# Graph network over sorted edges: message maxima, linear layers and layer norms

A Trainium2 kernel in raw Bass, and a series of changes to it. Each change is traced through the code, then its result is given.

The kernel runs three rounds over 100000 edges padded to 128 partitions of 784 steps, taken in 49 turns of 16. In each round the gpsimd queue gathers table rows into `gath`, the tensor queue sums pairs of steps into the four banks of `edge_ps`, and the vector queue keeps a running maximum per destination in `hist`, which the sync queue stores to `runs`. Runs that cross partitions are then joined through `side_ps`, and each node's maximum is added into `hv_sb`. Node tiles follow in seven groups of seven: `turn` transposes them through `side_ps`, `multiply` writes `edge_ps`, and the scalar queue copies both out in `turn_out` and `stage` (in round 2 the vector queue reads the products in place of `stage`), with layer norm in rounds 0 and 2. The engines are ordered only by explicit semaphores, several of which start at a nonzero value that stands for free buffers.

## The inputs

The reference program's inputs, by name, type and shape:

~~~text
x: float32 [6250, 256]
src: int32 [100000]
dst: int32 [100000]
edge_attr_64: float32 [100000, 64]
L0_gnn_theta_w: float32 [256, 256]
L0_gnn_theta_b: float32 [256]
L0_gnn_phi_w: float32 [256, 256]
L0_gnn_phi_b: float32 [256]
L1_gnn_W_in: float32 [256, 256]
L1_gnn_b_in: float32 [256]
L1_gnn_W_u0: float32 [320, 256]
L1_gnn_b_u0: float32 [256]
L1_gnn_W_u1: float32 [320, 256]
L1_gnn_b_u1: float32 [256]
L1_gnn_W_ro: float32 [256, 256]
L1_gnn_b_ro: float32 [256]
~~~

## The kernel

This version passes the check below.

~~~python
import concourse.bass as bass
from concourse import mybir
from concourse.alu_op_type import AluOpType as ALU
from contextlib import ExitStack
P = 128
NODES, EDGES, D, ED = 6250, 100000, 256, 64
KH = D // P
BODY = 16
TURNS = -(-EDGES // (P * BODY))
STEPS = TURNS * BODY
SLOTS = P * STEPS
CH = 4
NCH = BODY // CH
PAIRS = BODY // 2
BANKS = 4
HALF = BODY // 2
TILES = -(-NODES // P)
GT = 7
GROUPS = TILES // GT
NPAD = TILES * P
ROUNDS = 3
EPS = 1e-5
LOWEST = -3.0e38
FAR = 1 << 20
NONE_LOW, NONE_ZERO, SPARE = SLOTS, SLOTS + 1, SLOTS + 2
QSTEPS = 12
NORM_STEPS = 3 * GT + 2
CONV, IN, NEXT0, NEXT1, OUT = range(5)
assert GROUPS * GT == TILES and TURNS == TILES
def gnn_kernel(nc, a):
    f32, bf16, i32 = mybir.dt.float32, mybir.dt.bfloat16, mybir.dt.int32
    ACT = mybir.ActivationFunctionType
    tables = [nc.dram_tensor(f"table{r}", [NPAD, D], f32, kind="Internal").ap() for r in range(ROUNDS)]
    runs = nc.dram_tensor("runs", [SPARE + P, D], f32, kind="Internal").ap()
    runs_by_part = runs[0:SLOTS, :].rearrange("(p t) f -> p t f", p=P)
    x1T = nc.dram_tensor("x1T", [P, TILES * D], f32, kind="Internal").ap()
    halves = lambda w: w.rearrange("(h k) o -> k h o", h=KH)
    ctx = ExitStack()
    with ctx:
        def sb(name, shape, dt=f32):
            return ctx.enter_context(nc.sbuf_tensor(name, shape, dt))
        def sem(name):
            return ctx.enter_context(nc.semaphore(name))
        x_sb = sb("x_sb", [P, TILES, D])
        hv_sb = sb("hv_sb", [P, TILES, D])
        gath = sb("gath", [P, BODY, D])
        hist = sb("hist", [P, BODY, D])
        he_sb = sb("he_sb", [P, NCH, CH // 2 * P])
        src_sb = sb("src_sb", [P, STEPS], i32)
        dst_i = sb("dst_i", [P, STEPS], i32)
        dst_f = sb("dst_f", [P, STEPS + 1])
        keep = sb("keep", [P, STEPS])
        lift = sb("lift", [P, STEPS])
        idx_ring = sb("idx_ring", [P, BODY], i32)
        end_low = sb("end_low", [P, TILES], i32)
        end_zero = sb("end_zero", [P, TILES], i32)
        fix_from = sb("fix_from", [P, 1], i32)
        fix_to = sb("fix_to", [P, 1], i32)
        fix_rows = sb("fix_rows", [P, D])
        fix_T = sb("fix_T", [P, KH, P])
        lastrow = sb("lastrow", [P, P])
        lastrow_i = sb("lastrow_i", [P, P], i32)
        joins = sb("joins", [P, P])
        joins_lift = sb("joins_lift", [P, P])
        w_theta = sb("w_theta", [P, KH, D])
        w_phi = sb("w_phi", [P, KH, D])
        w_diff = sb("w_diff", [P, KH, D])
        w_in = sb("w_in", [P, KH, D])
        w_inT = sb("w_inT", [P, KH, D])
        w_n0 = sb("w_n0", [P, KH, D])
        w_in_n0 = sb("w_in_n0", [P, KH, D])
        w_n1 = sb("w_n1", [P, KH, D])
        w_ro = sb("w_ro", [P, KH, D])
        w_e = [sb(f"w_e{r}", [P, 2 * D]) for r in range(2)]
        b_in_col = sb("b_in_col", [P, KH])
        b_in_cols = sb("b_in_cols", [P, KH, P])
        b_full = sb("b_full", [P, 5, D])
        b_add = sb("b_add", [P, D])
        b_parts = sb("b_parts", [P, 5, D], bf16)
        rest = sb("rest", [P, 5, D])
        part = [sb(f"part{n}", [P, 5, D], bf16) for n in range(3)]
        row_is = sb("row_is", [P, 3])
        ones_bf = sb("ones_bf", [P, P], bf16)
        none_rows = sb("none_rows", [1, 2 * D])
        ident = sb("ident", [P, P])
        col_no = sb("col_no", [P, P])
        part_no = sb("part_no", [P, 1])
        node_no = sb("node_no", [P, 1])
        bounds = sb("bounds", [P, 2])
        next_i = sb("next_i", [P, 2], i32)
        next_f = sb("next_f", [P, 2])
        onehot = sb("onehot", [P, P])
        above = sb("above", [P, P])
        junk = sb("junk", [P, STEPS])
        counts = sb("counts", [P, 3])
        found = sb("found", [P, 4])
        at_end = sb("at_end", [P, 4])
        back_T = sb("back_T", [P, D])
        stats = sb("stats", [P, GT, nc.vector.BN_STATS_DIM])
        mv = sb("mv", [P, GT, nc.vector.BN_AGGR_DIM])
        std = sb("std", [P, GT])
        rstd = sb("rstd", [P, GT])
        shift = sb("shift", [P, GT])
        eps_col = sb("eps_col", [P, 1])
        work = [gath[:, k, :] for k in range(GT)]
        xT_ring = [gath[:, GT + k, :] for k in range(GT)]
        turned = [hist[:, k, :] for k in range(GT)]
        staged = [hist[:, GT + k, :] for k in range(GT)]
        assert 2 * GT < BODY
        edge_ps = ctx.enter_context(nc.psum_tensor("edge_ps", [P, BANKS, 2 * D], f32))
        side_ps = ctx.enter_context(nc.psum_tensor("side_ps", [P, 4, 2 * D], f32))
        product_ps = [edge_ps[:, k // 2, (k % 2) * D:(k % 2 + 1) * D] for k in range(GT)]
        turned_ps = [side_ps[:, k // 2, (k % 2) * D:(k % 2 + 1) * D] for k in range(GT)]
        tile_pairs = [(k, min(k + 2, GT)) for k in range(0, GT, 2)]
        pair_end = [min(k - k % 2 + 2, GT) for k in range(GT)]
        query_ps = side_ps[:, 0:2, :].rearrange("p b f -> p (b f)")
        back_ps = side_ps[:, 2, 0:D]
        cleared = sem("cleared")
        conv_loaded = sem("conv_loaded")
        w_loaded = sem("w_loaded")
        x_loaded = sem("x_loaded")
        none_written = sem("none_written")
        consts_made = sem("consts_made")
        setup_step = sem("setup_step")
        weights_mult = sem("weights_mult")
        xT_landed = [sem(f"xT_landed{k}") for k in range(GT)]
        staged_written = sem("staged_written")
        waits_met = sem("waits_met")
        idx_ready = sem("idx_ready")
        gathered = [sem(f"gathered{c}") for c in range(NCH)]
        he_loaded = [sem(f"he_loaded{c}") for c in range(NCH)]
        pair_summed = sem("pair_summed")
        state_done = sem("state_done")
        stored = [sem(f"stored{h}") for h in range(2)]
        query = sem("query")
        dst_rows = sem("dst_rows")
        back_loaded = sem("back_loaded")
        back_product = sem("back_product")
        back_kept = sem("back_kept")
        fix_turned = sem("fix_turned")
        fix_scanned = sem("fix_scanned")
        fix_back = sem("fix_back")
        fix_read = sem("fix_read")
        fix_joined = sem("fix_joined")
        fix_written = sem("fix_written")
        row_landed = [sem(f"row_landed{k}") for k in range(GT)]
        tile_made = sem("tile_made")
        norm_step = sem("norm_step")
        std_ready = sem("std_ready")
        normed = sem("normed")
        x1_kept = sem("x1_kept")
        x1T_written = sem("x1T_written")
        tile_turned = sem("tile_turned")
        turned_out = sem("turned_out")
        product = sem("product")
        product_out = sem("product_out")
        conv_loads = [(w_theta[:, :, :], halves(a["theta_wT"])), (w_phi[:, :, :], halves(a["phi_wT"]))]
        weight_loads = [
            (src_sb[:, :], a["src"]), (dst_i[:, :], a["dst"]),
            (next_i[0:P - 1, 0:1], a["dst"][1:P, 0:1]), (next_i[0:P - 1, 1:2], a["dst"][1:P, STEPS - 1:STEPS]),
            (lastrow_i[:, :], a["dst_last"].partition_broadcast(P)),
            (w_inT[:, :, :], halves(a["W_inT"])), (w_n0[:, :, :], halves(a["W_u0"][0:D, :])),
            (b_in_col[:, :], a["b_in"].rearrange("(h k) -> k h", h=KH)),
            (rest[:, CONV, :], a["theta_b"].partition_broadcast(P)), (b_add[:, :], a["phi_b"].partition_broadcast(P)),
            (rest[:, NEXT0, :], a["b_u0"].partition_broadcast(P)),
            (b_full[:, IN, :], a["b_in"].partition_broadcast(P)),
            (b_full[:, NEXT1, :], a["b_u1"].partition_broadcast(P)),
            (b_full[:, OUT, :], a["b_ro"].partition_broadcast(P)),
            (w_in[:, :, :], halves(a["W_in"])), (w_n1[:, :, :], halves(a["W_u1"][0:D, :])),
            (w_ro[:, :, :], halves(a["W_ro"])),
        ] + [(w_e[r][ED * s:ED * (s + 1), D * s:D * (s + 1)], a[f"W_u{r}"][D:D + ED, :])
             for r in range(2) for s in range(2)]
        CLEARS = 3
        setup_at = {}
        def of_tile(t, g, k):
            return t[:, bass.ds(g * GT + k, 1), :].rearrange("p a f -> p (a f)")
        def of_group(t, g):
            return t[:, bass.ds(g * GT, GT), :]
        def wait_turnable(eng, r, g, k):
            if r == 0:
                eng.wait_ge(normed, g * GT + k + 1)
            else:
                eng.wait_ge(tile_made, (r - 1) * TILES + g * GT + k + 1)
        block = ctx.enter_context(nc.Block())
        @block.vector
        def _(dve):
            done = [0]
            V = nc.vector
            def after():
                dve.wait_ge(setup_step, done[0])
            def step(ins):
                ins.then_inc(setup_step, 1)
                done[0] += 1
            dve.sem_inc(state_done, 2 * BANKS)
            dve.sem_inc(query, 1)
            dve.sem_inc(back_kept, 1)
            V.memset(next_i[:, :], FAR).then_inc(cleared, 1)
            V.memset(w_e[0][:, :], 0.0).then_inc(cleared, 1)
            V.memset(w_e[1][:, :], 0.0).then_inc(cleared, 1)
            step(V.memset(none_rows[:, 0:D], LOWEST))
            step(V.memset(none_rows[:, D:], 0.0))
            setup_at["none rows"] = done[0]
            dve.wait_ge(conv_loaded, 16 * len(conv_loads))
            step(V.tensor_tensor(w_diff[:, :, :], w_phi[:, :, :], w_theta[:, :, :], ALU.subtract))
            setup_at["conv weights"] = done[0]
            step(V.memset(hist[:, BODY - 1, :], 0.0))
            step(V.memset(ones_bf[:, :], 1.0))
            step(V.memset(eps_col[:, :], EPS))
            dve.wait_ge(consts_made, 2)
            step(V.tensor_scalar(ident[:, :], col_no[:, :], part_no[:, 0:1], None, ALU.is_equal))
            for n in range(3):
                step(V.tensor_scalar(row_is[:, n:n + 1], part_no[:, :], float(n), None, ALU.is_equal))
            dve.wait_ge(w_loaded, 16 * len(weight_loads))
            for h in range(KH):
                step(V.tensor_copy(b_in_cols[:, h, :], b_in_col[:, h:h + 1].to_broadcast([P, P])))
            setup_at["b_in columns"] = done[0]
            step(V.tensor_copy(dst_f[:, 0:STEPS], dst_i[:, :]))
            step(V.tensor_scalar(dst_f[:, STEPS:], part_no[:, :], float(STEPS), None, ALU.mult))
            step(V.tensor_copy(next_f[:, :], next_i[:, :]))
            step(V.tensor_copy(lastrow[:, :], lastrow_i[:, :]))
            step(V.memset(keep[:, 0:1], 0.0))
            step(V.memset(joins[:, 0:1], 0.0))
            after()
            step(V.tensor_tensor(keep[:, 1:], dst_f[:, 1:STEPS], dst_f[:, 0:STEPS - 1], ALU.is_equal))
            step(V.tensor_tensor(joins[:, 1:], lastrow[:, 1:], lastrow[:, 0:P - 1], ALU.is_equal))
            step(V.tensor_copy(bounds[:, 0:1], dst_f[:, 0:1]))
            step(V.tensor_copy(bounds[:, 1:2], next_f[:, 0:1]))
            after()
            step(V.memset(bounds[0:1, 0:1], 0.0))
            step(V.tensor_scalar(lift[:, :], keep[:, :], 1.0, -LOWEST, ALU.subtract, ALU.mult))
            step(V.tensor_scalar(joins_lift[:, :], joins[:, :], 1.0, -LOWEST, ALU.subtract, ALU.mult))
            step(V.tensor_copy(node_no[:, :], part_no[:, :]))
            after()
            def pick_rows(q, along):
                dve.wait_ge(query, QSTEPS * q + 1)
                V.tensor_scalar(above[:, :], along, bounds[:, 0:1], None, ALU.is_ge).then_inc(query, 1)
                dve.wait_ge(query, QSTEPS * q + 2)
                V.scalar_tensor_tensor(onehot[:, :], along, bounds[:, 1:2], above[:, :], ALU.is_lt,
                                       ALU.mult).then_inc(query, 1)
            def find_ends(q, nodes, at_low, at_zero, by):
                dve.wait_ge(dst_rows, q + 1)
                n = [QSTEPS * q + 3]
                def then(ins):
                    ins.then_inc(query, 1)
                    n[0] += 1
                def earlier():
                    dve.wait_ge(query, n[0])
                then(V.tensor_scalar(junk[:, :], query_ps[:, 0:STEPS], nodes, 0.0, ALU.is_le, ALU.add,
                                     accum_out=counts[:, 0:1]))
                earlier()
                then(V.tensor_scalar(junk[:, :], query_ps[:, 0:STEPS], nodes, 0.0, ALU.is_lt, ALU.add,
                                     accum_out=counts[:, 1:2]))
                then(V.tensor_scalar(counts[:, 2:3], counts[:, 0:1], query_ps[:, STEPS:STEPS + 1], -1.0, ALU.add, ALU.add))
                earlier()
                then(V.tensor_tensor(found[:, 0:1], counts[:, 0:1], counts[:, 1:2], ALU.is_gt))
                for m, (none, at) in enumerate(((NONE_LOW, at_low), (NONE_ZERO, at_zero))):
                    then(V.tensor_scalar(found[:, 1 + m:2 + m], counts[:, 2:3], float(none), None, ALU.subtract))
                earlier()
                for m, (none, at) in enumerate(((NONE_LOW, at_low), (NONE_ZERO, at_zero))):
                    then(V.tensor_scalar(at, found[:, 1 + m:2 + m], found[:, 0:1], float(none), ALU.mult, ALU.add))
                then(V.tensor_scalar(bounds[:, :], bounds[:, :], by, None, ALU.subtract))
                then(V.tensor_scalar(node_no[:, :], node_no[:, :], by, None, ALU.add))
            pick_rows(0, lastrow[:, :])
            find_ends(0, dst_f[:, STEPS - 1:STEPS], at_end[:, 0:1], at_end[:, 1:2], 0.0)
            dve.wait_ge(query, QSTEPS + 1)
            step(V.tensor_copy(fix_from[:, :], at_end[:, 0:1]))
            step(V.tensor_tensor(at_end[:, 2:3], dst_f[:, STEPS - 1:STEPS], next_f[:, 1:2], ALU.not_equal))
            step(V.tensor_scalar(at_end[:, 3:4], part_no[:, :], float(SPARE), None, ALU.add))
            after()
            step(V.tensor_tensor(at_end[:, 0:1], at_end[:, 0:1], at_end[:, 3:4], ALU.subtract))
            after()
            step(V.scalar_tensor_tensor(fix_to[:, :], at_end[:, 0:1], at_end[:, 2:3], at_end[:, 3:4], ALU.mult, ALU.add))
            setup_at["rows to fix"] = done[0]
            dve.wait_ge(weights_mult, 1)
            step(V.tensor_copy(w_in_n0[:, :, :], side_ps[:, 2:4, 0:D]))
            step(V.tensor_tensor(b_full[:, NEXT0, :], side_ps[:, 2, D:], rest[:, NEXT0, :], ALU.add))
            step(V.tensor_tensor(b_full[:, CONV, :], rest[:, CONV, :], b_add[:, :], ALU.add))
            after()
            step(V.tensor_copy(part[0][:, :, :], b_full[:, :, :]))
            after()
            step(V.tensor_tensor(rest[:, :, :], b_full[:, :, :], part[0][:, :, :], ALU.subtract))
            after()
            step(V.tensor_copy(part[1][:, :, :], rest[:, :, :]))
            after()
            step(V.tensor_tensor(rest[:, :, :], rest[:, :, :], part[1][:, :, :], ALU.subtract))
            after()
            step(V.tensor_copy(part[2][:, :, :], rest[:, :, :]))
            step(V.tensor_scalar(b_parts[:, :, :], part[0][:, :, :], row_is[:, 0:1], None, ALU.mult))
            for m in (1, 2):
                after()
                step(V.scalar_tensor_tensor(b_parts[:, :, :], part[m][:, :, :], row_is[:, m:m + 1], b_parts[:, :, :],
                                            ALU.mult, ALU.add))
            setup_at["all"] = done[0]
            def edge_maxima(r, i):
                for j in range(BODY):
                    if r == 0 and j == HALF:
                        pick_rows(i + 1, col_no[:, :])
                    if j % HALF == 0:
                        dve.wait_ge(stored[j // HALF], (r * TURNS + i + 1) * 16)
                    if j % 2 == 0:
                        dve.wait_ge(pair_summed, (r * TURNS + i) * PAIRS + j // 2 + 1 + PAIRS)
                    dve.wait_ge(state_done, (r * TURNS + i) * BODY + j + 2 * BANKS)
                    fresh = lift if r == 0 else keep
                    V.scalar_tensor_tensor(hist[:, j, :], hist[:, (j - 1) % BODY, :], fresh[:, bass.ds(i * BODY + j, 1)],
                                           edge_ps[:, (j // 2) % BANKS, (j % 2) * D:(j % 2 + 1) * D],
                                           ALU.add if r == 0 else ALU.mult, ALU.max).then_inc(state_done, 1)
                if r == 0:
                    find_ends(i + 1, node_no[:, 0:1], end_low[:, bass.ds(i, 1)], end_zero[:, bass.ds(i, 1)], float(P))
                if r < 2:
                    dve.wait_ge(back_product, r * TILES + i + 2)
                    V.tensor_copy(hv_sb[:, bass.ds(i, 1), :].rearrange("p a f -> p (a f)"), back_ps).then_inc(back_kept, 1)
            def join_runs(r):
                dve.wait_ge(fix_turned, r + 1)
                for h in range(KH):
                    V.tensor_tensor_scan(fix_T[:, h, :], (joins_lift if r == 0 else joins)[:, :],
                                         side_ps[:, 0, h * P:(h + 1) * P], 0.0,
                                         ALU.add if r == 0 else ALU.mult, ALU.max).then_inc(fix_scanned, 1)
                dve.wait_ge(fix_back, r + 1)
                dve.wait_ge(fix_read, 16 * (r + 1))
                V.tensor_tensor(fix_rows[:, :], side_ps[:, 1, 0:D], fix_rows[:, :], ALU.max).then_inc(fix_joined, 1)
            def norm_factors(n, g, tiles, summed):
                base = NORM_STEPS * (n * GROUPS + g)
                for k in range(GT):
                    summed(k).then_inc(norm_step, 1)
                    dve.wait_ge(norm_step, base + 2 * k + 1)
                    V.bn_stats(stats[:, k, :], tiles[k]).then_inc(norm_step, 1)
                dve.wait_ge(norm_step, base + 2 * GT)
                dve.sem_inc(waits_met, 1)
                for k in range(GT):
                    V.bn_aggr(mv[:, k, :], stats[:, k, :]).then_inc(norm_step, 1)
                dve.wait_ge(std_ready, n * GROUPS + g + 1)
                V.reciprocal(rstd[:, :], std[:, :]).then_inc(norm_step, 1)
                dve.wait_ge(norm_step, base + 3 * GT + 1)
                V.scalar_tensor_tensor(shift[:, :], mv[:, :, 0:1].rearrange("p k o -> p (k o)"), -1.0, rstd[:, :], ALU.mult,
                                       ALU.mult).then_inc(norm_step, 1)
            def conv_sums(g):
                def summed(k):
                    dve.wait_ge(row_landed[k], 16 * (g + 1))
                    dve.wait_ge(turned_out, g * GT + k + 1)
                    if k == 0:
                        dve.wait_ge(x1_kept, 16 * (g + 1))
                    return V.scalar_tensor_tensor(work[k], of_tile(hv_sb, g, k), 0.0, of_tile(x_sb, g, k), ALU.max, ALU.add)
                norm_factors(0, g, work, summed)
            def copy_tiles(r, g):
                for k in range(GT):
                    dve.wait_ge(row_landed[k], 16 * (r * GROUPS + g + 1))
                    dve.wait_ge(turned_out, r * TILES + g * GT + k + 1)
                    V.tensor_copy(work[k], of_tile(hv_sb, g, k)).then_inc(tile_made, 1)
            def out_sums(g):
                def summed(k):
                    dve.wait_ge(product, ROUNDS * TILES + g * GT + pair_end[k] + GT)
                    if k == 0:
                        dve.wait_ge(staged_written, 16 * (ROUNDS * GROUPS + g))
                    return V.scalar_tensor_tensor(staged[k], product_ps[k], 0.0, of_tile(x_sb, g, k), ALU.max, ALU.add)
                norm_factors(1, g, staged, summed)
            for r in range(ROUNDS):
                with dve.Fori(0, TURNS) as i:
                    edge_maxima(r, i)
                join_runs(r)
                if r == 0:
                    dve.wait_ge(x_loaded, 16)
                    with dve.Fori(0, GROUPS) as g:
                        conv_sums(g)
                if r == 1:
                    with dve.Fori(0, GROUPS) as g:
                        copy_tiles(1, g)
                if r == 2:
                    copy_tiles(2, 0)
                    with dve.Fori(0, GROUPS - 1) as g:
                        copy_tiles(2, g + 1)
                        out_sums(g)
                    out_sums(GROUPS - 1)
        @block.sync
        def _(sp):
            for h in range(2):
                sp.sem_inc(stored[h], 16)
            sp.sem_inc(x1_kept, 16)
            sp.sem_inc(x1T_written, 16)
            for to, of in conv_loads:
                sp.dma_start(to, of).then_inc(conv_loaded, 16)
            sp.wait_ge(cleared, CLEARS)
            for to, of in weight_loads:
                with nc.allow_non_contiguous_dma("small layouts"):
                    sp.dma_start(to, of).then_inc(w_loaded, 16)
            def write_table(r, g):
                sp.wait_ge(product_out, (r * GROUPS + g + 1) * GT + GT)
                sp.dma_start(tables[r][bass.ds(g * GT * P, GT * P), :].rearrange("(k p) f -> p k f", p=P),
                             hist[:, GT:2 * GT, :]).then_inc(staged_written, 16)
            def store_runs(r, i):
                for h in range(2):
                    sp.wait_ge(state_done, (r * TURNS + i) * BODY + (h + 1) * HALF + 2 * BANKS)
                    sp.dma_start(runs_by_part[:, bass.ds(i * BODY + h * HALF, HALF), :],
                                 hist[:, h * HALF:(h + 1) * HALF, :]).then_inc(stored[h], 16)
            def keep_x1(g):
                sp.wait_ge(normed, (g + 1) * GT)
                sp.dma_start(of_group(x_sb, g), gath[:, 0:GT, :]).then_inc(x1_kept, 16)
                sp.wait_ge(turned_out, (g + 1) * GT + GT)
                sp.dma_start(x1T[:, bass.ds(g * GT * D, GT * D)],
                             hist[:, 0:GT, :].rearrange("p k f -> p (k f)")).then_inc(x1T_written, 16)
            with sp.Fori(0, GROUPS) as g:
                write_table(0, g)
            sp.wait_ge(setup_step, setup_at["none rows"])
            sp.dma_start(runs[NONE_LOW:NONE_ZERO + 1, :].rearrange("a f -> (a f)").unsqueeze(0),
                         none_rows[:, :]).then_inc(none_written, 16)
            sp.dma_start(x_sb[:, :, :], a["x"].rearrange("(t p) f -> p t f", p=P)).then_inc(x_loaded, 16)
            with sp.Fori(0, TURNS) as i:
                store_runs(0, i)
            with sp.Fori(0, GROUPS) as g:
                keep_x1(g)
                write_table(1, g)
            with sp.Fori(0, TURNS) as i:
                store_runs(1, i)
            with sp.Fori(0, GROUPS) as g:
                write_table(2, g)
            with sp.Fori(0, TURNS) as i:
                store_runs(2, i)
            with sp.Fori(0, GROUPS - 1) as g:
                sp.wait_ge(normed, (GROUPS + g + 1) * GT)
                sp.dma_start(a["out"][bass.ds(g * GT * P, GT * P), :].rearrange("(k p) f -> p k f", p=P),
                             hist[:, GT:2 * GT, :]).then_inc(staged_written, 16)
            first, full = (GROUPS - 1) * GT * P, GT - 1
            sp.wait_ge(normed, 2 * TILES)
            sp.dma_start(a["out"][first:first + full * P, :].rearrange("(k p) f -> p k f", p=P),
                         hist[:, GT:GT + full, :]).then_inc(staged_written, 16)
            left = NODES - first - full * P
            sp.dma_start(a["out"][NODES - left:NODES, :], staged[full][0:left, :]).then_inc(staged_written, 16)
            sp.wait_ge(staged_written, 16 * ((ROUNDS + 1) * GROUPS + 1))
        @block.gpsimd
        def _(pool):
            nc.gpsimd.iota(col_no[:, :], [[1, P]], base=0, channel_multiplier=0,
                           allow_small_or_imprecise_dtypes=True).then_inc(consts_made, 1)
            nc.gpsimd.iota(part_no[:, :], [[0, 1]], base=0, channel_multiplier=1,
                           allow_small_or_imprecise_dtypes=True).then_inc(consts_made, 1)
            with pool.Fori(0, GROUPS) as g:
                for k in range(GT):
                    pool.wait_ge(product, g * GT + k + 1)
                    pool.dma_start(xT_ring[k], a["xT"][:, bass.ds((g * GT + k) * D, D)]).then_inc(xT_landed[k], 16)
            def gather_edges(r, i):
                for c in range(NCH):
                    if c % (NCH // 2) == 0:
                        pool.wait_ge(idx_ready, (r * TURNS + i) * 2 + c // (NCH // 2) + 1)
                    pool.wait_ge(pair_summed, (r * TURNS + i) * PAIRS + (c + 1) * CH // 2)
                    pool.sem_inc(waits_met, 1)
                    for j in range(c * CH, (c + 1) * CH):
                        pool.indirect_dma_start(gath[:, j, :], None, tables[r],
                                                bass.IndirectOffsetOnAxis(idx_ring[:, j:j + 1], 0)).then_inc(gathered[c], 16)
            def join_partitions(r):
                for h in range(2):
                    pool.wait_ge(stored[h], 16 * (TURNS * (r + 1) + 1))
                if r == 0:
                    pool.wait_ge(setup_step, setup_at["rows to fix"])
                pool.indirect_dma_start(fix_rows[:, :], None, runs[0:SLOTS, :],
                                        bass.IndirectOffsetOnAxis(fix_from[:, 0:1], 0)).then_inc(fix_read, 16)
                pool.wait_ge(fix_joined, r + 1)
                pool.indirect_dma_start(runs, bass.IndirectOffsetOnAxis(fix_to[:, 0:1], 0), fix_rows[:, :],
                                        None).then_inc(fix_written, 16)
            def add_maxima(r):
                pool.wait_ge(fix_written, 16 * (r + 1))
                pool.wait_ge(back_kept, (r + 1) * TILES + 1 if r < 2 else 2 * TILES + 1)
                if r == 0:
                    pool.wait_ge(none_written, 16)
                    pool.wait_ge(query, QSTEPS * (TILES + 1) + 1)
                for t in range(TILES):
                    if t >= GT:
                        pool.wait_ge(row_landed[t % GT], 16 * (r * GROUPS + t // GT))
                    rows = (end_low if r == 0 else end_zero)[:, t:t + 1]
                    pool.indirect_dma_start(hv_sb[:, t, :], None, runs[0:SPARE, :], bass.IndirectOffsetOnAxis(rows, 0),
                                            compute_op=ALU.add).then_inc(row_landed[t % GT], 16)
            for r in range(ROUNDS):
                pool.wait_ge(staged_written, 16 * GROUPS * (r + 1))
                with pool.Fori(0, TURNS) as i:
                    gather_edges(r, i)
                join_partitions(r)
                add_maxima(r)
        @block.scalar
        def _(act):
            act.sem_inc(turned_out, GT)
            act.sem_inc(product_out, GT)
            def stage(r, g):
                for k, end in tile_pairs:
                    act.wait_ge(product, r * TILES + g * GT + end + GT)
                    if k == 0 and not (r == 0 and isinstance(g, int)):
                        act.wait_ge(staged_written, 16 * (r * GROUPS + g))
                    nc.scalar.copy(hist[:, GT + k:GT + end, :].rearrange("p k f -> p (k f)"),
                                   edge_ps[:, k // 2, 0:(end - k) * D]).then_inc(product_out, end - k)
            def feed_edges(r, i):
                for c in range(NCH):
                    act.wait_ge(pair_summed, (r * TURNS + i) * PAIRS + (c + 1) * CH // 2)
                    if r > 0:
                        act.dma_start(he_sb[:, c, :], a["he"][:, bass.ds((i * NCH + c) * (CH // 2) * P, CH // 2 * P)]
                                      ).then_inc(he_loaded[c], 16)
                    if c % 2 == 1:
                        j = (c - 1) * CH
                        nc.scalar.copy(idx_ring[:, j:j + 2 * CH], src_sb[:, bass.ds(i * BODY + j, 2 * CH)]
                                       ).then_inc(idx_ready, 1)
                if r < 2:
                    act.wait_ge(back_product, r * TILES + i + 1)
                    act.dma_start(back_T[:, :], (a["xT"] if r == 0 else x1T)[:, bass.ds(i * D, D)]).then_inc(back_loaded, 16)
            def turn_out(r, g):
                for k, end in tile_pairs:
                    act.wait_ge(tile_turned, r * TILES + g * GT + end)
                    act.wait_ge(product, r * TILES + g * GT + end + GT)
                    if r == 0 and k == 0:
                        act.wait_ge(x1T_written, 16 * (g + 1))
                    nc.scalar.copy(hist[:, k:end, :].rearrange("p k f -> p (k f)"),
                                   side_ps[:, k // 2, 0:(end - k) * D]).then_inc(turned_out, end - k)
            def layer_norm(n, g, tiles):
                act.wait_ge(norm_step, NORM_STEPS * (n * GROUPS + g) + 3 * GT)
                nc.scalar.activation(std[:, :], mv[:, :, 1:2].rearrange("p k o -> p (k o)"), ACT.Sqrt,
                                     bias=eps_col[:, 0:1]).then_inc(std_ready, 1)
                act.wait_ge(norm_step, NORM_STEPS * (n * GROUPS + g + 1))
                for k in range(GT):
                    nc.scalar.activation(tiles[k], tiles[k], ACT.Identity, bias=shift[:, k:k + 1],
                                         scale=rstd[:, k:k + 1]).then_inc(normed, 1)
            stage(0, 0)
            with act.Fori(1, GROUPS) as g:
                stage(0, g)
            act.wait_ge(w_loaded, 16 * len(weight_loads))
            with act.Fori(0, TURNS) as i:
                feed_edges(0, i)
            layer_norm(0, 0, work)
            turn_out(0, 0)
            with act.Fori(1, GROUPS) as g:
                layer_norm(0, g, work)
                stage(1, g - 1)
                turn_out(0, g)
            stage(1, GROUPS - 1)
            act.wait_ge(x1T_written, 16 * (GROUPS + 1))
            with act.Fori(0, TURNS) as i:
                feed_edges(1, i)
            with act.Fori(0, GROUPS) as g:
                turn_out(1, g)
                stage(2, g)
            with act.Fori(0, TURNS) as i:
                feed_edges(2, i)
            turn_out(2, 0)
            with act.Fori(0, GROUPS - 1) as g:
                turn_out(2, g + 1)
                layer_norm(1, g, staged)
            layer_norm(1, GROUPS - 1, staged)
        @block.tensor
        def _(pe):
            T = nc.tensor
            pe.sem_inc(pair_summed, PAIRS)
            pe.sem_inc(product, GT)
            pe.sem_inc(back_product, 1)
            def linear(to, left, right, bias=None):
                for h in range(KH):
                    last = T.matmul(to, left[:, h * P:(h + 1) * P], right[:, h, :], start=(h == 0),
                                    stop=(bias is None and h == KH - 1))
                if bias is not None:
                    last = T.matmul(to, ones_bf[:, :], b_parts[:, bias, :], start=False, stop=True)
                return last
            pe.wait_ge(setup_step, setup_at["conv weights"])
            with pe.Fori(0, GROUPS) as g:
                for k in range(GT):
                    pe.wait_ge(xT_landed[k], 16 * g + 16)
                    pe.wait_ge(product_out, g * GT + pair_end[k])
                    linear(product_ps[k], xT_ring[k], w_diff).then_inc(product, 1)
            def pick(q):
                pe.wait_ge(query, QSTEPS * q + 3)
                for lo, hi in ((0, 2 * D), (2 * D, STEPS + 1)):
                    last = T.matmul(query_ps[:, lo:hi], onehot[:, :], dst_f[:, lo:hi], start=True, stop=True)
                last.then_inc(dst_rows, 1)
            pick(0)
            pe.wait_ge(setup_step, setup_at["b_in columns"])
            for m in range(KH):
                for h in range(KH):
                    T.matmul(side_ps[:, 2 + m, 0:D], w_inT[:, h, m * P:(m + 1) * P], w_n0[:, h, :], start=(h == 0),
                             stop=(h == KH - 1))
            for h in range(KH):
                last = T.matmul(side_ps[:, 2, D:], b_in_cols[:, h, :], w_n0[:, h, :], start=(h == 0), stop=(h == KH - 1))
            last.then_inc(weights_mult, 1)
            def messages(r, i):
                for c in range(NCH):
                    if r > 0:
                        pe.wait_ge(he_loaded[c], 16 * ((r - 1) * TURNS + i + 1))
                    for q in range(c * CH // 2, (c + 1) * CH // 2):
                        pe.wait_ge(state_done, ((r * TURNS + i) * PAIRS + q + 1) * 2)
                        bank = edge_ps[:, q % BANKS, :]
                        if r > 0:
                            at = (q % (CH // 2)) * P
                            T.matmul(bank, he_sb[:, c, at:at + P], w_e[r - 1][:, :], start=True, stop=False)
                        if q == c * CH // 2:
                            pe.wait_ge(gathered[c], 16 * CH * (r * TURNS + i + 1))
                        T.matmul(bank, ident[:, :], gath[:, 2 * q:2 * q + 2, :].rearrange("p s f -> p (s f)"),
                                 start=(r == 0), stop=True).then_inc(pair_summed, 1)
                    if c == 1 and r < 2:
                        pe.wait_ge(back_loaded, 16 * (r * TILES + i + 1))
                        pe.wait_ge(back_kept, r * TILES + i + 1)
                        linear(back_ps, back_T, w_theta if r == 0 else w_in,
                               CONV if r == 0 else IN).then_inc(back_product, 1)
                if r == 0:
                    pick(i + 1)
            def turn(r, g):
                for k in range(GT):
                    wait_turnable(pe, r, g, k)
                    pe.wait_ge(turned_out, r * TILES + g * GT + pair_end[k])
                    for h in range(KH):
                        last = T.transpose(turned_ps[k][:, h * P:(h + 1) * P], work[k][:, h * P:(h + 1) * P], ident[:, :])
                    last.then_inc(tile_turned, 1)
            def multiply(r, g):
                for k in range(GT):
                    pe.wait_ge(turned_out, r * TILES + g * GT + k + 1 + GT)
                    if r < 2:
                        pe.wait_ge(product_out, (r + 1) * TILES + g * GT + pair_end[k])
                    elif not (isinstance(g, int) and g == 0):
                        pe.wait_ge(norm_step, NORM_STEPS * (GROUPS + g - 1) + 2 * pair_end[k] - 1)
                    linear(product_ps[k], turned[k], (w_in_n0, w_n1, w_ro)[r],
                           (NEXT0, NEXT1, OUT)[r]).then_inc(product, 1)
            for r in range(ROUNDS):
                if r == 0:
                    pe.wait_ge(setup_step, setup_at["all"])
                pe.wait_ge(product_out, (r + 1) * TILES + GT)
                with pe.Fori(0, TURNS) as i:
                    messages(r, i)
                pe.wait_ge(state_done, (r + 1) * STEPS + 2 * BANKS)
                if r == 0:
                    pe.wait_ge(query, QSTEPS * (TILES + 1) + 1)
                for h in range(KH):
                    last = T.transpose(side_ps[:, 0, h * P:(h + 1) * P], hist[:, BODY - 1, h * P:(h + 1) * P], ident[:, :])
                last.then_inc(fix_turned, 1)
                pe.wait_ge(fix_scanned, KH * (r + 1))
                for h in range(KH):
                    last = T.transpose(side_ps[:, 1, h * P:(h + 1) * P], fix_T[:, h, :], ident[:, :])
                last.then_inc(fix_back, 1)
                pe.wait_ge(fix_joined, r + 1)
                if r < 2:
                    with pe.Fori(0, GROUPS) as g:
                        turn(r, g)
                        multiply(r, g)
                else:
                    turn(2, 0)
                    multiply(2, 0)
                    with pe.Fori(1, GROUPS) as g:
                        turn(2, g)
                        multiply(2, g)
def kernel(x, src, dst, edge_attr_64, L0_gnn_theta_w, L0_gnn_theta_b, L0_gnn_phi_w, L0_gnn_phi_b, L1_gnn_W_in,
           L1_gnn_b_in, L1_gnn_W_u0, L1_gnn_b_u0, L1_gnn_W_u1, L1_gnn_b_u1, L1_gnn_W_ro, L1_gnn_b_ro):
    import numpy as np
    import concourse.bacc as bacc
    from concourse.bass_utils import run_bass_kernel_spmd
    def pad(v, n, fill=0):
        v = np.asarray(v)
        return np.concatenate([v, np.full((n - v.shape[0],) + v.shape[1:], fill, v.dtype)])
    x_pad = pad(x, NPAD)
    dst_pad = pad(dst, SLOTS, NPAD).reshape(P, STEPS)
    he = pad(edge_attr_64, SLOTS).reshape(P, STEPS // 2, 2, ED)
    arrays = {
        "x": x_pad,
        "xT": x_pad.reshape(TILES, P, KH, P).transpose(3, 0, 2, 1).reshape(P, TILES * D),
        "src": pad(src, SLOTS).reshape(P, STEPS),
        "dst": dst_pad,
        "dst_last": dst_pad[:, STEPS - 1],
        "he": he.transpose(2, 3, 1, 0).reshape(P, STEPS // 2 * P),
        "theta_wT": np.asarray(L0_gnn_theta_w).T, "theta_b": L0_gnn_theta_b,
        "phi_wT": np.asarray(L0_gnn_phi_w).T, "phi_b": L0_gnn_phi_b,
        "W_in": L1_gnn_W_in, "W_inT": np.asarray(L1_gnn_W_in).T, "b_in": L1_gnn_b_in,
        "W_u0": L1_gnn_W_u0, "b_u0": L1_gnn_b_u0, "W_u1": L1_gnn_W_u1, "b_u1": L1_gnn_b_u1,
        "W_ro": L1_gnn_W_ro, "b_ro": L1_gnn_b_ro,
    }
    nc = bacc.Bacc("TRN2", target_bir_lowering=False, num_devices=1)
    given, aps = {}, {}
    for name, v in arrays.items():
        v = np.ascontiguousarray(v)
        given[f"in_{name}"] = v
        aps[name] = nc.dram_tensor(f"in_{name}", v.shape, mybir.dt.from_np(v.dtype), kind="ExternalInput").ap()
    aps["out"] = nc.dram_tensor("out_nodes", [NODES, D], mybir.dt.float32, kind="ExternalOutput").ap()
    gnn_kernel(nc, aps)
    return run_bass_kernel_spmd(nc, [given], core_ids=[0]).results[0]["out_nodes"]
~~~

## The check

Each version is built for the chip and then run in the instruction-level simulator with its race detector on. The run must end, and the outputs must be finite and agree with the reference within bounds. A version can fail by a data race (a PSUM bank conflict among them), a semaphore race, a deadlock, NaN or inf, wrong values, a read of memory that it has not written, or a refusal by the build. The simulator fills memory that was never written with NaN and refuses most reads of bytes that still belong to an earlier tile.

## Change 1, to the kernel above

~~~diff
--- before.py
+++ after.py
@@ -611,12 +611,10 @@
             for r in range(ROUNDS):
                 if r == 0:
                     pe.wait_ge(setup_step, setup_at["all"])
-                pe.wait_ge(product_out, (r + 1) * TILES + GT)
+                    pe.wait_ge(product_out, TILES + GT)
                 with pe.Fori(0, TURNS) as i:
                     messages(r, i)
                 pe.wait_ge(state_done, (r + 1) * STEPS + 2 * BANKS)
-                if r == 0:
-                    pe.wait_ge(query, QSTEPS * (TILES + 1) + 1)
                 for h in range(KH):
                     last = T.transpose(side_ps[:, 0, h * P:(h + 1) * P], hist[:, BODY - 1, h * P:(h + 1) * P], ident[:, :])
                 last.then_inc(fix_turned, 1)
~~~

The change keeps the tensor queue's `product_out` wait before `messages` for round 0 only, and drops its `query` wait before the transposes that set `fix_turned`. Two things are to be checked: whether `stage` has finished reading `edge_ps` when rounds 1 and 2 first write it, and whether the last `find_ends` has finished reading `query_ps` when the transposes write `side_ps`.

Round 0 still waits for `product_out` at 56. In round 1 the first write of `edge_ps` is the `he_sb` matmul into bank 0. Its waits are `he_loaded[0]`, raised by a DMA that the scalar queue issues after `stage(1, GROUPS - 1)`, and `state_done` at 786, already passed. Issuing a DMA does not wait for a scalar copy to complete, so bank 0 is unordered. That fault lies in round 1.

`query_ps` covers banks 0 and 1 of `side_ps`. In the last turn, `i` = 48, the vector queue raises `state_done` to 784 + 8 = 792 at `j` = 15, and only then enters `find_ends(i + 1, ...)`, which waits for `dst_rows` at 50 and reads `query_ps` three times. The tensor queue raises `dst_rows` in `pick(49)`, finds `state_done` at 792 and transposes into `side_ps[:, 0, ...]`. The dropped threshold, 12 * 50 + 1 = 601, counted all those reads.

Now the `ALU.is_le` read and the transpose use one bank and all 128 partitions unordered. This ends round 0, so it is met before the `edge_ps` fault.

Verdict: it fails with a data race.

Result: the version failed with a data race.

~~~text
PsumBankConflict: PSUM bank conflict (core 0): PE WRITE(side_ps) and the earlier DVE READ(side_ps) both use PSUM bank 4, partitions 0-31, and nothing orders them: the earlier instruction is DVE instruction #1468 and engine PE is only synchronized with DVE instructions through #1467. Two engines may not access one 2048-byte PSUM bank within the same 32-partition quadrant at the same time, reads included and whether or not their bytes overlap (here partitions 0-127 on DVE and 0-127 on PE): the bank is one single-ported RAM per partition and the hardware does not arbitrate. On trn2 the NEFF runs to completion and NRT reports TRAINIUM_NC_ERROR_TYPE_PSUM_COLLISION (NRT_EXEC_COMPLETED_WITH_ERR, code 1004), a colliding read can return corrupted data and a colliding Activation or DVE write is mostly dropped; measured for every pairing of a PE write, an Activation read or write and a DVE read or write in one block, clean across quadrants and across banks. Order the two with a semaphore wait, or put them on different banks. (neuron-cc's scheduler fences such pairs, in a pass concourse does not run; Tile serializes the accesses to each PSUM bank.)
[cut]
~~~

## Change 2, to the kernel above

~~~diff
--- before.py
+++ after.py
@@ -555,7 +555,7 @@
             with pe.Fori(0, GROUPS) as g:
                 for k in range(GT):
                     pe.wait_ge(xT_landed[k], 16 * g + 16)
-                    pe.wait_ge(product_out, g * GT + pair_end[k])
+                    pe.wait_ge(product_out, g * GT + k + 1)
                     linear(product_ps[k], xT_ring[k], w_diff).then_inc(product, 1)
             def pick(q):
                 pe.wait_ge(query, QSTEPS * q + 3)
@@ -595,7 +595,7 @@
             def turn(r, g):
                 for k in range(GT):
                     wait_turnable(pe, r, g, k)
-                    pe.wait_ge(turned_out, r * TILES + g * GT + pair_end[k])
+                    pe.wait_ge(turned_out, r * TILES + g * GT + k + 1)
                     for h in range(KH):
                         last = T.transpose(turned_ps[k][:, h * P:(h + 1) * P], work[k][:, h * P:(h + 1) * P], ident[:, :])
                     last.then_inc(tile_turned, 1)
~~~

The change lowers two tensor-queue thresholds, on `product_out` in the first product loop and on `turned_out` in `turn`, from `pair_end[k]` to `k + 1` within the group. Two things are to be checked: whether the `product_out` wait still implies that `stage` has copied both tiles of the `edge_ps` bank, and whether the `turned_out` wait still implies that `turn_out` has copied both tiles of the `side_ps` bank.

`stage` copies one bank per instruction, `edge_ps[:, k // 2, 0:(end - k) * D]`, and each copy adds `end - k` to `product_out`: 2, 2, 2, 1. With the initial 7, the count when group `g` of the product loop meets the copies of group `g - 1` runs through 7g, 7g + 2, 7g + 4, 7g + 6, 7g + 7. The new threshold is 7g + k + 1. For odd `k` and for `k` = 6 it equals the old one; for `k` = 0, 2, 4 it is odd within the group, 7g + 1, 3 or 5, and the next value the count takes is 7g + 2, 4 or 6. The Trainium skill's PSUM page calls ScalarE's queue strict FIFO, so that value means the whole bank was copied.

`turn_out` adds the same 2, 2, 2, 1 to `turned_out`, also from 7. With n = 7r + g, the count passes 7n, 7n + 2, 7n + 4, 7n + 6, 7n + 7 and `turn` asks for 7n + k + 1. Each threshold again falls on a finished two-tile copy, or on the single tile 6, so both banks stay ordered.

Verdict: it passes the check.

Result: the version passed the check.

## Change 3, to the kernel above

~~~diff
--- before.py
+++ after.py
@@ -611,7 +611,7 @@
             for r in range(ROUNDS):
                 if r == 0:
                     pe.wait_ge(setup_step, setup_at["all"])
-                pe.wait_ge(product_out, (r + 1) * TILES + GT)
+                    pe.wait_ge(product_out, TILES + GT)
                 with pe.Fori(0, TURNS) as i:
                     messages(r, i)
                 pe.wait_ge(state_done, (r + 1) * STEPS + 2 * BANKS)
~~~

The change moves the tensor queue's `product_out` wait ahead of `messages` under `r == 0`, so rounds 1 and 2 enter `messages` without it. Two things are to be checked: whether the `he_sb` matmul that precedes the `gathered` wait writes its `edge_ps` bank only after `stage` has read it, and whether the `gathered` wait orders the remaining banks after their `stage` copies.

`messages` in round 1 starts with the `he_sb` matmul into `edge_ps[:, 0, :]`, behind two waits. `state_done` at 786 was passed when round 0 ended at 792. `he_loaded[0]` at 16 comes from a DMA that the scalar queue issues after `stage(1, GROUPS - 1)`; its own waits, `x1T_written` at 128 and `pair_summed` at 394, do not depend on that `stage`. The Trainium skill's PSUM page says the sequencer waits for earlier instructions to be dispatched, not completed, so `he_loaded[0]` does not cover the copies. The tensor queue's last `product_out` wait, in `multiply(0, 6)`, reaches 49 + 42 + 7 = 98: `stage(1, 5)`. The `k` = 0 copy of `stage(1, 6)` reads bank 0 unordered against this matmul.

The `gathered[0]` wait follows that matmul. The gathers stand behind `staged_written` at 224, and `write_table(1, 6)` waits for `product_out` at 105, every copy. The matmuls for `q` = 1, 2 and 3 come after it, so banks 1 to 3 hold.

Bank 0 is written by the tensor engine and read by the scalar engine on all 128 partitions with nothing between them.

Verdict: it fails with a data race.

Result: the version failed with a data race.

~~~text
PsumBankConflict: PSUM bank conflict (core 0): PE WRITE(edge_ps) and the earlier Activation READ(edge_ps) both use PSUM bank 0, partitions 0-31, and nothing orders them: the earlier instruction is Activation instruction #284 and engine PE is only synchronized with Activation instructions through #283. Two engines may not access one 2048-byte PSUM bank within the same 32-partition quadrant at the same time, reads included and whether or not their bytes overlap (here partitions 0-127 on Activation and 0-127 on PE): the bank is one single-ported RAM per partition and the hardware does not arbitrate. On trn2 the NEFF runs to completion and NRT reports TRAINIUM_NC_ERROR_TYPE_PSUM_COLLISION (NRT_EXEC_COMPLETED_WITH_ERR, code 1004), a colliding read can return corrupted data and a colliding Activation or DVE write is mostly dropped; measured for every pairing of a PE write, an Activation read or write and a DVE read or write in one block, clean across quadrants and across banks. Order the two with a semaphore wait, or put them on different banks. (neuron-cc's scheduler fences such pairs, in a pass concourse does not run; Tile serializes the accesses to each PSUM bank.)
[cut]
~~~
